# A change to a kernel

A Trainium2 kernel in raw Bass. Each change is traced through the code before it is run; then its result is given, and at the end why.

## The inputs

From the reference program:

~~~python
kernel_name = 'mk_lm_tower_d1_tok_ids768_r4_19dda6'
~~~

The reference program's inputs, by name, type and shape:

~~~text
x: int32 [8, 256]
L0_tok_embed_table: float32 [12565, 64]
L0_tok_proj_up: float32 [192, 64]
L0_attn_Wq: float32 [192, 192]
L0_attn_bq: float32 [192]
L0_attn_Wk: float32 [192, 192]
L0_attn_bk: float32 [192]
L0_attn_Wv: float32 [192, 192]
L0_attn_bv: float32 [192]
L0_ffn_Wg: float32 [192, 4]
L0_ffn_bg: float32 [4]
L0_ffn_We: float32 [4, 192, 4]
L0_ffn_be: float32 [4, 4]
L0_ffn_W1: float32 [4, 4, 192, 768]
L0_ffn_b1: float32 [4, 4, 768]
L0_ffn_W2: float32 [4, 4, 768, 192]
L0_ffn_b2: float32 [4, 4, 192]
L0_ffn_Wp: float32 [192, 192]
L0_ffn_bp: float32 [192]
L0_ffn_gamma: float32 [192]
L0_ffn_beta: float32 [192]
~~~

## The kernel

This version passes the check below. Parts that the changes do not touch are left out, as marked.

~~~python
from contextlib import ExitStack
import numpy as np
import concourse.bass as bass
from concourse import mybir
F32 = mybir.dt.float32
F16 = mybir.dt.float16
BF16 = mybir.dt.bfloat16
I32 = mybir.dt.int32
U32 = mybir.dt.uint32
ALU = mybir.AluOpType
ACT = mybir.ActivationFunctionType
AX = mybir.AxisListType
P = 128
EPS = 1e-5
def at_least(eng, sem, count):
    if isinstance(count, int) and count <= 0:
        return
    eng.wait_ge(sem, count)
def lm_tower(nc, x, table, proj, Wq, bq, Wk, bk, Wv, bv, Wg, bg, We, be, W1, b1, W2, b2, Wp, bp, gamma, beta, out):
    B, S = x.shape
    VOCAB, RANK = table.shape
    D = proj.shape[0]
    G, E = We.shape[0], We.shape[2]
    H = W1.shape[3]
    NT = B * S // P
    TOKENS = NT * P
    CB = S // P
    DR = D - P
    D1 = D + 1
    R1 = RANK + 1
    DL = D + 4 * (1 + G)
    EX = G * E
    K = 2
    HC = H // P
    C = 1 + G
    SLOTS = 4
    ROUNDS = -(-(K * TOKENS // P + EX - 1) // SLOTS)
    ST = ROUNDS * SLOTS
    STP = ST + 2 * SLOTS
    GROUP = 8
    OWN = 20
    LOWEST = -3.0e38
    LOAD1, LOAD2 = 48, 16
    DG = D // DR
    BUSY = 9
    LATE = 3
    EARLY = (B - LATE) * CB
    FULL = K * TOKENS // P // SLOTS
    AHEAD = (FULL + 1) * SLOTS - 1
    assert (CB, RANK, K) == (2, 64, 2) and HC * P == H and S == CB * P
    ROW = 2 * D
    HB = HC // 2
    x_rows = nc.dram_tensor("x_rows", [TOKENS, ROW], F32).ap()
    y_rows = nc.dram_tensor("y_rows", [K * TOKENS + SLOTS * P, D], F32).ap()
    with ExitStack() as ctx:
        def sb(name, shape, dt=F32):
            return ctx.enter_context(nc.sbuf_tensor(name, shape, dt))
        def sem(name):
            return ctx.enter_context(nc.semaphore(name))
        diff = sb("diff", [P, P])
        ident = sb("ident", [P, P])
        before = sb("before", [P, P], BF16)
# ... lines 63 to 76 left out
        PT = sb("PT", [P, CB, DL])
# ... lines 78 to 119 left out
        r4 = sb("r4", [P, NT * C])
        pmax = sb("pmax", [P, NT, C])
        lx_t, lg_t = (a[:, :, :].rearrange("p (i c) e -> p i c e", c=C) for a in (lx, lg))
        pg1 = sb("pg1", [P, NT, G])
        first = sb("first", [P, NT, C, 4])
        first_v = first[:, :, :, :].rearrange("p i c e -> p (i c) e")
        pmax_v = pmax[:, :, :].rearrange("p i c -> p (i c)")
# ... lines 127 to 129 left out
        second = sb("second", [P, NT, G])
        gmax2 = sb("gmax2", [P, NT])
# ... lines 132 to 134 left out
        wk = sb("wk", [P, K, NT])
# ... lines 136 to 153 left out
        tiles_used = sb("tiles_used", [1, 1], I32)
        steps_loaded = sb("steps_loaded", [1, 1], I32)
        place = sb("place", [P, NT, EX])
        placed = sb("placed", [P, K, NT, EX])
        slot_i = sb("slot_i", [P, K * NT], I32)
        slot_t = sb("slot_t", [P, 2, K * NT], I32)
        slot_p = sb("slot_p", [P, K * NT])
        inv = sb("inv", [P, 4, ST])
        token_of = sb("token_of", [P, STP], I32)
        dest_of = sb("dest_of", [P, ST], I32)
        mixw = sb("mixw", [P, NT, D + EX + 1])
        wsel = sb("wsel", [P, NT, EX])
        xg = [sb(f"xg{u}", [P, ROW]) for u in range(SLOTS)]
        xs = [sb(f"xs{u}", [P, DG, P]) for u in range(2)]
        W1_s = [sb(f"W1_s{u}", [P, DG, H // 2]) for u in range(SLOTS)]
        b1_s = [sb(f"b1_s{u}", [P, HC]) for u in range(SLOTS)]
        W2_s = [sb(f"W2_s{u}", [P, HC, D]) for u in range(SLOTS)]
        hT = [sb(f"hT{u}", [P, H]) for u in range(2)]
        yo = [sb(f"yo{u}", [P, D]) for u in range(SLOTS)]
        ys = sb("ys", [P, K, NT, D])
        room = ys[:, 0, :, :].rearrange("p i d -> p (i d)").bitcast(F16)
        hot_lane = room[:, 0:K * NT * P].rearrange("p (m l) -> p m l", l=P)
        hot_tile = room[:, K * NT * P:K * NT * (P + ST)].rearrange("p (m t) -> p m t", t=ST)
        stats_w = sb("stats_w", [P, 2, 8])
        ss3, ve3, sd3_s, rs3, tn3 = (sb(n, [P, NT]) for n in ("ss3", "ve3", "sd3_s", "rs3", "tn3"))
# ... lines 179 to 183 left out
        pA = [ctx.enter_context(nc.psum_tensor(f"pA{u}", [P, 1024], F32)) for u in range(2)]
        pX = [ctx.enter_context(nc.psum_tensor(f"pX{u}", [P, 512], F32)) for u in range(2)]
        pY = [ctx.enter_context(nc.psum_tensor(f"pY{u}", [P, 512], F32)) for u in range(2)]
        def units(v, j):
            return pA[v][:, 512 * (j // HB) + j % HB * P:512 * (j // HB) + (j % HB + 1) * P]
# ... lines 189 to 206 left out
        ps_tot = pX[1][:, 0:NT * EX].rearrange("p (e i) -> p e i", e=EX)
        ps_inv = pY[0][:, 0:ST]
        ps_expert_row = pY[1][0:1, 0:P]
        ps_experts = pY[1][0:1, 0:STP]
        def ps_y(i):
            banks = [pY[0], pY[1], pA[0][:, 0:512], pA[0][:, 512:1024], pA[1][:, 0:512], pA[1][:, 512:1024]]
            return banks[i // 2 % 6][:, i % 2 * D:(i % 2 + 1) * D]
        GROUPS = [(0, 4), (4, 8), (8, 12), (12, 14), (14, 16)]
        ROOT_AT = {hi + 4: (g, lo, hi) for g, (lo, hi) in enumerate(GROUPS)}
        ids_in = sem("ids_in")
        gathered = [sem(f"gathered{b}") for b in range(B)]
        proj_in, vkq_in, gate_in, tail_in, b2_in, b2p_in = (sem(n) for n in (
            "proj_in", "vkq_in", "gate_in", "tail_in", "b2_in", "b2p_in"))
        consts, idle_set, warm_set = sem("consts"), sem("idle_set"), sem("warm_set")
        dve_done = sem("dve_done")
# ... lines 222 to 241 left out
        hot, inv_mm, routed, pool_done, slots_known, ends_known, experts_known, proj_twice = (sem(n) for n in (
            "hot", "inv_mm", "routed", "pool_done", "slots_known", "ends_known", "experts_known", "proj_twice"))
        resid = sem("resid")
        pool_passed = sem("pool_passed")
        tok_in = [sem(f"tok_in{u}") for u in range(SLOTS)]
        w1_in = [sem(f"w1_in{u}") for u in range(SLOTS)]
        w2_in = [sem(f"w2_in{u}") for u in range(SLOTS)]
        sent = [sem(f"sent{u}") for u in range(SLOTS)]
        xs_mm, xs_ev, up_mm, gelu_done, down_mm, y_ev = (sem(n) for n in (
            "xs_mm", "xs_ev", "up_mm", "gelu_done", "down_mm", "y_ev"))
        w1_free, w2_free = sem("w1_free"), sem("w2_free")
        moe_done, y_half, pe_passed = sem("moe_done"), sem("y_half"), sem("pe_passed")
        ys_in = [sem(f"ys_in{b}") for b in range(B)]
        y1w, mix_done, mixT_mm, mixT_ev, proj_mm, fin_done, fin_out = (sem(n) for n in (
            "y1w", "mix_done", "mixT_mm", "mixT_ev", "proj_mm", "fin_done", "fin_out"))
        var3, sd3, squared, z_done, centred = (sem(n) for n in ("var3", "sd3", "squared", "z_done", "centred"))
        W1_e = W1.rearrange("g e d h -> (g e) d h")
        b1_e = b1.rearrange("g e h -> (g e) h")
        W2_e = W2.rearrange("g e (j p) d -> (g e) p j d", p=P)
        x_store = x_rows.rearrange("(p i) d -> p i d", i=NT)
        y_load = y_rows[0:K * TOKENS, :].rearrange("(k p i) d -> k p i d", k=K, i=NT)
        out_b = out.rearrange("b (p c) d -> b p c d", c=CB)
        STEPS = B + 3
        def stage(s, off):
            return 0 <= s - off < B
        def norms(s):
            return slice(0, 2 if stage(s, 3) else 1) if s < B else slice(3, 3 + LATE)
        def tiles_in_use(eng):
            eng.wait_ge(experts_known, 1)
            return eng.value_load(tiles_used[0:1, 0:1], min_val=FULL * SLOTS, max_val=ST)
        block = ctx.enter_context(nc.Block())
        @block.sync
        def _(sp):
# ... lines 275 to 296 left out
            for b in range(B):
                sp.wait_ge(x2_done, b + 1)
                rows = slice(CB * b, CB * b + CB)
                for twin in range(2):
                    sp.dma_start(x_store[:, rows, :].rearrange("p i (g n f) -> p i g n f", g=DG, n=2)[:, :, :, twin, :],
                                 x2[:, rows, :].rearrange("p i (g f) -> p i g f", g=DG)).then_inc(x2_out, 16)
            sp.wait_ge(b2p_ev, 1)
            sp.dma_start(Wp_r[DR:DR + EX, :], b2p[:, :]).then_inc(b2p_in, 16)
            sp.wait_ge(experts_known, 1)
            sp.wait_ge(runs_known, 1)
            def load_w1(e, u):
                for n in range(2):
                    sp.dma_start(W1_s[u][n * DR:(n + 1) * DR, :, :], W1_e[bass.ds(e, 1), :, n * H // 2:(n + 1) * H // 2].rearrange(
                        "a (g f) h -> (a f) g h", g=DG)).then_inc(w1_in[u], 16)
                with nc.allow_non_contiguous_dma(reason="one expert's bias in columns"):
                    sp.dma_start(b1_s[u][:, :], b1_e[bass.ds(e, 1), :].rearrange("a (j p) -> p (a j)", p=P)).then_inc(w1_in[u], 16)
            def load_w2(e, u):
                sp.dma_start(W2_s[u][:, :, :], W2_e[bass.ds(e, 1)].rearrange("a p j d -> (a p) j d")).then_inc(w2_in[u], 16)
            for t in range(SLOTS):
                if t > 1:
                    sp.wait_ge(pool_passed, t)
                e = sp.value_load(expert[0:1, bass.ds(t, 1)], min_val=0, max_val=EX - 1)
                load_w1(e, t)
                if t == 1:
                    sp.wait_ge(pool_passed, t)
                load_w2(e, t)
            def renew(t, v, free):
                new = sp.value_load(expert[0:1, bass.ds(t, 1)], min_val=0, max_val=EX - 1)
                old = sp.value_load(expert[0:1, bass.ds(t - SLOTS, 1)], min_val=0, max_val=EX - 1)
                sp.wait_ge(gelu_done, free)
                sp.sem_inc(w1_free, 1)
                with sp.If(new != old):
                    load_w1(new, v)
                    sp.wait_ge(down_mm, free)
                    sp.sem_inc(w2_free, 1)
                    load_w2(new, v)
                with sp.Else():
                    sp.sem_inc(w1_in[v], LOAD1)
                    sp.wait_ge(down_mm, free)
                    sp.sem_inc(w2_in[v], LOAD2)
            def body(t, u):
                renew(t + SLOTS - 1, (u + SLOTS - 1) % SLOTS, t)
# ... lines 339 to 352 left out
            for u in range(SLOTS):
                sp.wait_ge(sent[u], (used + (SLOTS - 1 - u)) // SLOTS * 16)
            sp.sem_inc(moe_done, 1)
            for b in range(B):
                sp.dma_start(ys[:, :, CB * b:CB * b + CB, :].rearrange("p k i d -> p k (i d)"),
                             y_load[:, :, CB * b:CB * b + CB, :].rearrange("k p i d -> p k (i d)")).then_inc(ys_in[b], 16)
            for b in range(B):
                sp.wait_ge(fin_done, b + 1)
                sp.dma_start(out_b[b], fin[:, CB * b:CB * b + CB, :]).then_inc(fin_out, 16)
            sp.wait_ge(fin_out, 16 * B)
        @block.gpsimd
        def _(pool):
# ... lines 365 to 368 left out
            for i in range(NT):
                pool.indirect_dma_start(emb[:, i, :], None, table, bass.IndirectOffsetOnAxis(
                    ap=ids[:, i:i + 1].bitcast(U32), axis=0)).then_inc(gathered[i // CB], 16)
            pool.iota(lane[:, :], [[1, P]], base=0, channel_multiplier=0, **iota).then_inc(consts, 1)
            pool.iota(rank4[:, :], [[-1, G]], base=G, channel_multiplier=0, **iota).then_inc(consts, 1)
            pool.iota(fill[:, :], [[-1, SLOTS - 1]], base=SLOTS - 1, channel_multiplier=0, **iota).then_inc(consts, 1)
            pool.iota(row_id[:, 0, :], [[1, NT]], base=1, channel_multiplier=NT, **iota).then_inc(consts, 1)
            pool.iota(row_id[:, 1, :], [[-1, NT]], base=-1, channel_multiplier=-NT, **iota).then_inc(consts, 1)
            pool.iota(dump[:, :, :], [[0, ROUNDS], [P, SLOTS]], base=K * TOKENS, channel_multiplier=1, **iota).then_inc(consts, 1)
            pool.memset(token_of[:, ST:STP], 0).then_inc(consts, 1)
            for i in range(NT):
                if i % CB == 0:
# ... lines 381 to 388 left out
            def linked(ins):
                steps[0] += 1
                ins.then_inc(pool_done, 1)
                pool.wait_ge(pool_done, steps[0])
# ... lines 393 to 400 left out
            while width:
                into = past[:, 0:width] if width > 1 else expert_f[:, :]
                linked(pool.tensor_tensor(into, past[:, 0:width], past[:, width:2 * width], ALU.add))
                width //= 2
            pool.tensor_scalar(expert_f[:, :], expert_f[:, :], float(EX - 1), None, ALU.min).then_inc(experts_counted, 1)
            pool.wait_ge(tokens_known, 1)
            pool.wait_ge(x2_out, 32 * B)
            def gather(t):
                u = t % SLOTS
                at_least(pool, xs_mm, t - SLOTS + 1)
                pool.indirect_dma_start(xg[u][:, :], None, x_rows, bass.IndirectOffsetOnAxis(
                    ap=token_of[:, t:t + 1].bitcast(U32), axis=0)).then_inc(tok_in[u], 16)
            def scatter(t):
                u = t % SLOTS
                pool.wait_ge(y_ev, t + 1)
                pool.indirect_dma_start(y_rows, bass.IndirectOffsetOnAxis(
                    ap=dest_of[:, t:t + 1].bitcast(U32), axis=0), yo[u][:, :], None).then_inc(sent[u], 16)
            for t in range(SLOTS):
                gather(t)
                pool.sem_inc(pool_passed, 1)
            pool.wait_ge(tail_in, 48)
            pool.wait_ge(x2_done, B)
            pool.wait_ge(routed, 1)
            used = tiles_in_use(pool)
            loaded = pool.value_load(steps_loaded[0:1, 0:1], min_val=AHEAD, max_val=ST)
            gather(SLOTS)
            gather(SLOTS + 1)
            for t in range(ST):
                ahead = t + SLOTS + 2
                if ahead < FULL * SLOTS + 2:
                    gather(ahead)
                elif ahead < ST + 2:
                    with pool.If(used > ahead - 2):
                        gather(ahead)
                if t < FULL * SLOTS:
                    scatter(t)
                else:
                    with pool.If(used > t):
                        scatter(t)
                if SLOTS <= t < SLOTS + NT:
                    pool.tensor_tensor(h2[:, t - SLOTS, :], h2[:, t - SLOTS, :], bet[:, :], ALU.add).then_inc(resid, 1)
            for u in range(SLOTS):
                pool.wait_ge(w2_in[u], (loaded + (SLOTS - 1 - u)) // SLOTS * LOAD2)
                pool.wait_ge(tok_in[u], (used + (SLOTS + 1 - u)) // SLOTS * 16)
        @block.scalar
        def _(act):
            def copy(dst, src, s=None):
                ins = nc.scalar.activation(dst, src, ACT.Copy)
                if s is not None:
                    ins.then_inc(s, 1)
            loads = [0]
            def load_table(function):
                loads[0] += 1
                nc.scalar.activation(idle[:, loads[0]:loads[0] + 1], idle[:, 0:1], function)
            def exponentials(lo, hi):
                act.wait_ge(lg_ready, 1 if lo == 0 else 2)
                nc.scalar.activation(lg[:, C * lo:C * hi, :], lx[:, C * lo:C * hi, :], ACT.Exp).then_inc(lg_exp, 1)
            act.wait_ge(projT_mm, 1)
            act.wait_ge(zeros, 1)
# ... lines 460 to 466 left out
            def low_turned(b):
                act.wait_ge(low_mm, b + 1)
                copy(lowT[:, b, :], ps_low, low_ev)
            def roots(s, count):
                act.wait_ge(var12, count)
                nc.scalar.activation(sd[:, norms(s), :], ve[:, norms(s), :], ACT.Sqrt).then_inc(sd12, 1)
            low_turned(0)
            for s in range(STEPS):
# ... lines 475 to 505 left out
                if s == 1:
# ... lines 507 to 510 left out
                    act.wait_ge(M1_mm, 1)
                    nc.scalar.activation(M1T[0:R1, :], ps_m1, ACT.Copy, scale=float(D) ** -0.5).then_inc(M1_ev, 1)
                    act.wait_ge(gates_mm, 1)
                    copy(M2[0:R1, D:DL], ps_M2g, M2_ev)
# ... lines 515 to 540 left out
            def body(t, u, loads):
                v = u % 2
                act.wait_ge(up_mm, t + 1)
                at_least(act, down_mm, t - 1)
                act.wait_ge(w1_in[u], loads)
                for j in range(HC):
                    ins = nc.scalar.activation(hT[v][:, j * P:(j + 1) * P], units(v, j), ACT.Gelu, bias=b1_s[u][:, j:j + 1])
                ins.then_inc(gelu_done, 1)
            for u in range(SLOTS):
                body(u, u, LOAD1)
            with act.Fori(1, FULL) as i:
                for u in range(SLOTS):
                    body(i * SLOTS + u, u, LOAD1 * (i + 1))
            used = tiles_in_use(act)
            with act.Fori(FULL, ROUNDS) as i:
                for u in range(SLOTS):
                    with act.If(used > i * SLOTS + u):
                        body(i * SLOTS + u, u, LOAD1 * (i + 1))
            load_table(ACT.Sqrt)
            def scaled(i):
                act.wait_ge(ys_in[i // CB], 16)
                nc.scalar.activation(ys[:, 0, i, :], ys[:, 0, i, :], ACT.Copy, scale=wk[:, 0, i:i + 1]).then_inc(y1w, 1)
            def turned_mix(j):
                act.wait_ge(mixT_mm, j + 1)
                at_least(act, proj_mm, j - 1)
                copy(mixT_m[:, j % 2, :], pX[j % 2][:, 0:P])
                copy(mixT_r[:, j % 2, :], pX[j % 2][0:DR + EX + 1, P:2 * P], mixT_ev)
            def square(i):
                act.wait_ge(proj_mm, i // 2 * 2 + 2)
                nc.scalar.activation(ys[:, 1, i, :], ps_y(i), ACT.Square, accum_out=ss3[:, i:i + 1]).then_inc(squared, 1)
            for i in range(NT + 5):
                if i in ROOT_AT:
                    g, lo, hi = ROOT_AT[i]
                    act.wait_ge(var3, g + 1)
                    nc.scalar.activation(sd3_s[:, lo:hi], ve3[:, lo:hi], ACT.Sqrt).then_inc(sd3, 1)
                if i < NT:
                    scaled(i)
                if 2 <= i < NT + 2:
                    turned_mix(i - 2)
                if 4 <= i < NT + 4:
                    square(i - 4)
        @block.vector
        def _(dve):
            made = [0]
            def link(ins):
                made[0] += 1
                ins.then_inc(dve_done, 1)
                dve.wait_ge(dve_done, made[0])
            nc.vector.memset(warm[:, :], 1.0).then_inc(warm_set, 1)
            for buffer in (PcT, PT, M1T, M2, lT, gram, gv, bb):
                ins = nc.vector.memset(buffer[:], 0.0)
            ins.then_inc(zeros, 1)
            nc.vector.memset(ones[:, :], 1.0)
            nc.vector.memset(carry[:, :, :], 1.0)
            nc.vector.memset(unit[:, :], 1.0)
            nc.vector.memset(idle[:, :], 1.0).then_inc(idle_set, 1)
            nc.vector.memset(mixw[:, :, D + EX:D + EX + 1], 1.0)
            nc.vector.memset(mean_w[:, :], 1.0 / D)
            link(nc.vector.memset(lh[:, :, :, RANK:R1], 1.0))
            nc.vector.memset(carry[:, :, 0:1], 0.0)
            dve.wait_ge(consts, 1)
            nc.vector.tensor_scalar(ident[:, :], diff[:, :], 0.0, None, ALU.is_equal).then_inc(masks, 1)
            dve.wait_ge(proj_in, 16)
            nc.vector.tensor_copy(proj_s[:, :, 1, :], proj_s[:, :, 0, :]).then_inc(proj_twice, 1)
            nc.vector.tensor_scalar(before[:, :], diff[:, :], 0.0, -1.0, ALU.is_gt, ALU.add).then_inc(masks, 1)
            dve.wait_ge(consts, 2)
            nc.vector.tensor_scalar(step_i[:, 1:2], step_i[:, 0:1], 2, None, ALU.arith_shift_right)
# ... lines 608 to 622 left out
            dve.wait_ge(vkq_in, 112)
            nc.vector.tensor_copy(vkqc[:, :, :, RANK:R1], vkq[:, :, :, D:D1]).then_inc(kq_bias, 1)
            def root_input(n, ready):
                nc.vector.tensor_scalar(ve[:, n, :], mv[:, n, :, 1], EPS, 0.25, ALU.add, ALU.mult).then_inc(ready, 1)
            def newton(n):
                link(nc.vector.tensor_tensor(tn[:, n, :], rs[:, n, :], ve[:, n, :], ALU.mult))
                return nc.vector.tensor_tensor(tn[:, n, :], tn[:, n, :], sd[:, n, :], ALU.add)
            def inverse_root(n, root, count):
                dve.wait_ge(root, count)
                link(nc.vector.reciprocal(rs[:, n, :], sd[:, n, :]))
                link(newton(n))
                link(nc.vector.reciprocal(rs[:, n, :], tn[:, n, :]))
            V = nc.vector
            def exponents(lo, hi, n):
                rows = slice(C * lo, C * hi)
                N = C * (hi - lo)
                lg_v = lg[:, rows, :].rearrange("p (i c) e -> p i (c e)", c=C)
                link(V.tensor_tensor(lg_v, raw[:, lo:hi, :], rs2[:, lo:hi].unsqueeze(2).to_broadcast([P, hi - lo, 4 * C]), ALU.mult))
                link(V.tensor_tensor(lg_v, lg_v, gate_b[:, :, :].rearrange("p c e -> p (c e)").unsqueeze(1).to_broadcast(
                    [P, hi - lo, 4 * C]), ALU.add))
                link(V.tensor_reduce(r4[:, rows], lg[:, rows, :], AX.X, ALU.max))
                V.tensor_tensor(lx[:, rows, :], lg[:, rows, :], r4[:, rows].unsqueeze(2).to_broadcast([P, N, 4]),
                                ALU.subtract).then_inc(lg_ready, 1)
            def top(chosen, best, prob, n, keys, kbest):
                link(V.tensor_reduce(best, prob, AX.X, ALU.max))
                link(V.tensor_tensor(chosen, prob, best.unsqueeze(2).to_broadcast([P, n, 4]), ALU.is_equal))
                link(V.tensor_tensor(keys, chosen, rank4[:, :].unsqueeze(1).to_broadcast([P, n, 4]), ALU.mult))
                link(V.tensor_reduce(kbest, keys, AX.X, ALU.max))
                return V.tensor_tensor(chosen, keys, kbest.unsqueeze(2).to_broadcast([P, n, 4]), ALU.is_equal)
            def pick(lo, hi):
                rows, tiles, n = slice(C * lo, C * hi), slice(lo, hi), hi - lo
                N = C * n
                dve.wait_ge(lg_ready, 1 if lo == 0 else 2)
                link(V.scalar_tensor_tensor(out=key[:, rows, :], in0=lx[:, rows, :], scalar=0.0,
                                            in1=rank4[:, :].unsqueeze(1).to_broadcast([P, N, 4]),
# ... lines 658 to 752 left out
            pairs = [P, SLOTS - 1, K * NT]
            def one_hots(hots, numbers, lo, hi):
                shape = [P, hi - lo, hots.shape[2]]
                return V.tensor_tensor(hots[:, lo:hi, :], lane[:, 0:shape[2]].unsqueeze(1).to_broadcast(shape),
                                       numbers[:, lo:hi].unsqueeze(2).to_broadcast(shape), ALU.is_equal)
            def hot_lanes(lo, hi):
                one_hots(hot_lane, slot_h, lo, hi).then_inc(hot, hi - lo)
            link(V.tensor_tensor(beyond[:, :, :], slot_p[:, :].unsqueeze(1).to_broadcast(pairs),
                                 run_end[:, :].unsqueeze(2).to_broadcast(pairs), ALU.is_ge))
# ... lines 762 to 764 left out
            dve.wait_ge(pos_step, 1)
            V.tensor_reduce(moved[:, :], beyond[:, :, :].rearrange("p k m -> p m k"), AX.X, ALU.add).then_inc(pos_step, 1)
            dve.wait_ge(pos_step, 2)
            V.scalar_tensor_tensor(out=step_h[:, :], in0=slot_p[:, :], scalar=float(SLOTS), in1=moved[:, :],
# ... lines 769 to 775 left out
            dve.wait_ge(hot_own, K * NT // GROUP)
            V.tensor_tensor(hot_tile[:, OWN:K * NT, :], hot_tile[:, OWN:K * NT, :],
                            row_id[:, :, :].rearrange("p k i -> p (k i)")[:, OWN:K * NT].unsqueeze(2).to_broadcast(
                                [P, K * NT - OWN, ST]), ALU.mult).then_inc(hot_late, 1)
            for lo in range(2 * GROUP, K * NT, GROUP // 2):
                hot_lanes(lo, lo + GROUP // 2)
            dve.wait_ge(inv_mm, 1)
            V.tensor_scalar(inv[:, 0, :], ps_inv, 0.0, float(TOKENS), ALU.is_lt, ALU.mult)
            link(V.tensor_scalar(inv[:, 1, :], ps_inv, -1.0, None, ALU.mult))
            link(V.tensor_tensor(inv[:, 1, :], inv[:, 1, :], ps_inv, ALU.max))
            V.tensor_scalar(token_of[:, 0:ST], inv[:, 1, :], -1.0, 0.0, ALU.add, ALU.max).then_inc(tokens_known, 1)
            V.tensor_scalar(inv[:, 2, :], inv[:, 1, :], 0.5, None, ALU.is_gt)
            link(V.tensor_tensor(inv[:, 3, :], inv[:, 1, :], inv[:, 0, :], ALU.add))
            spare = dump[:, :, :].rearrange("p a b -> p (a b)")
            link(V.scalar_tensor_tensor(out=inv[:, 3, :], in0=inv[:, 3, :], scalar=-1.0, in1=spare,
                                        op0=ALU.add, op1=ALU.subtract))
            link(V.tensor_tensor(inv[:, 3, :], inv[:, 3, :], inv[:, 2, :], ALU.mult))
            V.tensor_tensor(dest_of[:, :], inv[:, 3, :], spare, ALU.add).then_inc(routed, 1)
            def turned(t, v):
                dve.wait_ge(xs_mm, t + 1)
                at_least(dve, up_mm, t - 1)
                for n in range(2):
                    ins = V.tensor_copy(xs[v][:, :, n * DR:(n + 1) * DR], pX[n][:, 0:D].rearrange("p (g t) -> p g t", g=DG))
                ins.then_inc(xs_ev, 1)
            turned(0, 0)
            link(V.reciprocal(pmax_v, r4[:, :]))
            link(V.tensor_tensor(pg1[:, :, :], second[:, :, :], lg_t[:, :, 0, :], ALU.mult))
            link(V.tensor_reduce(gmax2[:, :], pg1[:, :, :], AX.X, ALU.add))
            link(V.tensor_tensor(gmax2[:, :], gmax2[:, :], pmax[:, :, 0], ALU.mult))
            for k, (group, gw) in enumerate(((first[:, :, 0, :], pmax[:, :, 0]), (second[:, :, :], gmax2[:, :]))):
                link(V.tensor_tensor(wg_[:, :, :], group, pmax[:, :, 1:C], ALU.mult))
                link(V.tensor_reduce(wk[:, k, :], wg_[:, :, :], AX.X, ALU.add))
                link(V.tensor_tensor(wk[:, k, :], wk[:, k, :], gw, ALU.mult))
            turned(1, 1)
            for k in range(K):
                V.tensor_tensor(placed[:, k, :, :], sel[:, k, :, :],
                                wk[:, k, :].unsqueeze(2).to_broadcast([P, NT, EX]), ALU.mult)
            link(V.tensor_copy(wsel[:, :, :], sel[:, 0, :, :]))
            link(V.tensor_tensor(mixw[:, :, D:D + EX], placed[:, 0, :, :], placed[:, 1, :, :], ALU.add))
            def body(t, u, i):
                v = u % 2
                turned(t + 2, v)
                dve.wait_ge(down_mm, t + 1)
                at_least(dve, sent[u], 16 * i)
                V.tensor_copy(yo[u][:, :], pY[0][:, 0:D]).then_inc(y_half, 1)
                dve.wait_ge(y_half, t + 1)
                V.tensor_tensor(yo[u][:, :], pY[1][:, 0:D], yo[u][:, :], ALU.add).then_inc(y_ev, 1)
            for u in range(SLOTS):
                body(u, u, 0)
            dve.wait_ge(b2p_in, 16)
            weights = ((0, Wp_m[:, :], slice(0, P)), (1, Wp_r[:, :], slice(0, DR + EX + 1)))
            for n, w, rows in weights:
                ins = V.bn_stats(stats_w[rows, n, 0:6], w)
            link(ins)
            for n, w, rows in weights:
                ins = V.bn_aggr(stats_w[rows, n, 6:8], stats_w[rows, n, 0:6])
            link(ins)
# ... lines 833 to 835 left out
            with dve.Fori(1, FULL) as i:
                for u in range(SLOTS):
                    body(i * SLOTS + u, u, i)
            used = tiles_in_use(dve)
            with dve.Fori(FULL, ROUNDS) as i:
                for u in range(SLOTS):
                    with dve.If(used > i * SLOTS + u):
                        body(i * SLOTS + u, u, i)
            dve.wait_ge(resid, NT)
            def mix(i):
                dve.wait_ge(y1w, i + 1)
                V.scalar_tensor_tensor(out=mixw[:, i, 0:D], in0=ys[:, 1, i, :], scalar=wk[:, 1, i:i + 1],
                                       in1=ys[:, 0, i, :], op0=ALU.mult, op1=ALU.add).then_inc(mix_done, 1)
            def scaled_down(i):
                dve.wait_ge(proj_mm, i + 1)
                V.scalar_tensor_tensor(out=fin[:, i, :], in0=ps_y(i), scalar=rs3[:, i:i + 1], in1=gam[:, :],
                                       op0=ALU.mult, op1=ALU.mult).then_inc(z_done, 1)
                if i % CB == CB - 1:
                    tiles = slice(i + 1 - CB, i + 1)
                    dve.wait_ge(z_done, i + 1)
                    V.tensor_tensor(fin[:, tiles, :], fin[:, tiles, :], h2[:, tiles, :], ALU.add).then_inc(fin_done, 1)
            pending = []
            for i in range(NT + 5):
                if i in ROOT_AT:
                    g, lo, hi = ROOT_AT[i]
                    dve.wait_ge(squared, hi)
                    V.tensor_scalar(ve3[:, lo:hi], ss3[:, lo:hi], 0.25 / D, 0.25 * EPS, ALU.mult, ALU.add).then_inc(var3, 1)
                if i < NT:
                    mix(i)
                for j in pending[0:2 if i >= NT else 1]:
                    scaled_down(j)
                pending = pending[2 if i >= NT else 1:]
                if i in ROOT_AT:
                    dve.wait_ge(sd3, g + 1)
                    link(V.reciprocal(rs3[:, lo:hi], sd3_s[:, lo:hi]))
                    link(V.tensor_tensor(tn3[:, lo:hi], rs3[:, lo:hi], ve3[:, lo:hi], ALU.mult))
                    link(V.tensor_tensor(tn3[:, lo:hi], tn3[:, lo:hi], sd3_s[:, lo:hi], ALU.add))
                    link(V.reciprocal(rs3[:, lo:hi], tn3[:, lo:hi]))
                    pending = pending + list(range(lo, hi))
            for j in pending:
                scaled_down(j)
        @block.tensor
        def _(pe):
            def two(out_ap, m_l, m_r, r_l, r_r):
                pe.matmul(out_ap, m_l, r_l, start=True, stop=False)
                return pe.matmul(out_ap, m_r, r_r, start=False, stop=True)
            def fill_idle(count, tile):
                for _ in range(count):
                    pe.matmul(pX[0][:, 0:P], tile, tile, start=True, stop=True)
            pe.wait_ge(warm_set, 1)
# ... lines 886 to 911 left out
            def halves(out_ap, lhsT, rhs):
                for c in range(2):
                    mm = pe.matmul(out_ap, lhsT(c), rhs(c), start=(c == 0), stop=(c == 1))
                return mm
# ... lines 916 to 931 left out
            def low_turn(b):
                pe.wait_ge(gathered[b], 16 * CB)
                at_least(pe, low_ev, b)
                pe.transpose(ps_low, emb[:, CB * b:CB * b + CB, :].rearrange("p c r -> p (c r)"),
                             ident[:, :]).then_inc(low_mm, 1)
# ... lines 937 to 1003 left out
            for m in range(K * NT):
                pe.wait_ge(hot, (m // (GROUP // 2) + 1) * (GROUP // 2) if m >= 2 * GROUP else (m // GROUP + 1) * GROUP)
                if m < OWN:
                    pe.wait_ge(hot_row, m // 4 + 1)
                else:
                    pe.wait_ge(hot_late, 1)
                mm = pe.matmul(ps_inv, hot_lane[:, m, :], hot_tile[:, m, :], start=(m == 0), stop=(m == K * NT - 1))
            mm.then_inc(inv_mm, 1)
            def keep_busy(scratch):
                for _ in range(BUSY):
                    pe.matmul(scratch, ident[:, :], ident[:, :], start=True, stop=True)
            keep_busy(pA[1][:, 0:P])
            half_rows = [slice(n * DR, (n + 1) * DR) for n in range(2)]
            def turn(t, u, loads):
                pe.wait_ge(tok_in[u], loads)
                at_least(pe, xs_ev, t)
                pe.sem_inc(pe_passed, 1)
                for g in range(DG):
                    for n, rows in enumerate(half_rows):
                        mm = pe.transpose(pX[n][:, g * DR:(g + 1) * DR], xg[u][rows, g * P:(g + 1) * P], ident[rows, rows])
                mm.then_inc(xs_mm, 1)
            def up(t, u, loads):
                v = u % 2
                pe.wait_ge(xs_ev, t + 1)
                pe.wait_ge(w1_in[u], loads)
                at_least(pe, gelu_done, t - 1)
                pe.sem_inc(pe_passed, 1)
                for g in range(DG):
                    for j in range(HB):
                        for n, rows in enumerate(half_rows):
                            mm = pe.matmul(units(v, n * HB + j), W1_s[u][rows, g, j * P:(j + 1) * P], xs[v][rows, g, :],
                                           start=(g == 0 and j == 0), stop=(g == DG - 1), skip_group_check=True)
                mm.then_inc(up_mm, 1)
            def down(t, u, loads):
                v = u % 2
                pe.wait_ge(w2_in[u], loads)
                pe.wait_ge(gelu_done, t + 1)
                at_least(pe, y_ev, t)
                pe.sem_inc(pe_passed, 1)
                for j in range(HC):
                    for n, rows in enumerate(half_rows):
                        mm = pe.matmul(pY[n][:, 0:D], hT[v][rows, j * P:(j + 1) * P], W2_s[u][rows, j, :],
                                       start=(j == 0), stop=(j == HC - 1))
                mm.then_inc(down_mm, 1)
# ... lines 1048 to 1050 left out
            def next_up(t, u, i):
                up(t + 1, (u + 1) % SLOTS, LOAD1 * (i + (2 if u == SLOTS - 1 else 1)))
            def next_turn(t, u, i):
                turn(t + 2, (u + 2) % SLOTS, 16 * (i + (2 if u >= SLOTS - 2 else 1)))
            def body(t, u, i):
                next_turn(t, u, i)
                next_up(t, u, i)
                down(t, u, LOAD2 * (i + 1))
            for u in range(SLOTS):
                body(u, u, 0)
            with pe.Fori(1, FULL) as i:
                for u in range(SLOTS):
                    body(i * SLOTS + u, u, i)
            used = tiles_in_use(pe)
            with pe.Fori(FULL, ROUNDS) as i:
                for u in range(SLOTS):
                    with pe.If(used > i * SLOTS + u):
                        next_turn(i * SLOTS + u, u, i)
                        with pe.If(used > i * SLOTS + u + 1):
                            next_up(i * SLOTS + u, u, i)
                        down(i * SLOTS + u, u, LOAD2 * (i + 1))
            pe.wait_ge(moe_done, 1)
            keep_busy(pA[1][:, 0:P])
            for i in range(NT + 1):
                if i < NT:
                    pe.wait_ge(mix_done, i + 1)
                    at_least(pe, mixT_ev, i - 1)
                    pe.transpose(pX[i % 2][:, 0:P], mixw[:, i, 0:P], ident[:, :])
                    pe.transpose(pX[i % 2][0:DR + EX + 1, P:2 * P], mixw[:, i, P:D + EX + 1], ident[:, :]).then_inc(mixT_mm, 1)
                if i >= 1:
                    j = i - 1
                    if j == 0:
                        pe.wait_ge(centred, 1)
                    pe.wait_ge(mixT_ev, j + 1)
                    at_least(pe, z_done, j // 2 * 2 - 10)
                    two(ps_y(j), mixT_m[:, j % 2, :], mixT_r[:, j % 2, :], Wp_m[:, :], Wp_r[:, :]).then_inc(proj_mm, 1)
_INS = ["x", "L0_tok_embed_table", "L0_tok_proj_up", "L0_attn_Wq", "L0_attn_bq", "L0_attn_Wk", "L0_attn_bk", "L0_attn_Wv",
        "L0_attn_bv", "L0_ffn_Wg", "L0_ffn_bg", "L0_ffn_We", "L0_ffn_be", "L0_ffn_W1", "L0_ffn_b1", "L0_ffn_W2",
        "L0_ffn_b2", "L0_ffn_Wp", "L0_ffn_bp", "L0_ffn_gamma", "L0_ffn_beta"]
def kernel(**inputs):
# ... lines 1091 to 1094 left out
    for name in _INS:
        a = np.ascontiguousarray(inputs[name])
        arrays[f"in_{name}_dram"] = a
        args.append(nc.dram_tensor(f"in_{name}_dram", a.shape, mybir.dt.from_np(a.dtype), kind="ExternalInput").ap())
    shape = (*inputs["x"].shape, inputs["L0_tok_proj_up"].shape[0])
    out = nc.dram_tensor("out_0_dram", shape, F32, kind="ExternalOutput").ap()
# ... lines 1101 to 1104 left out
~~~

## The check

Each version is built for the chip and then run in the instruction-level simulator with its race detector on. The run must end, and the outputs must be finite and agree with the reference within bounds. A version can fail by a data race, a semaphore race, a deadlock, NaN or inf, wrong values, a read of memory that it has not written, or a refusal by the build. The simulator fills memory that was never written with NaN and refuses most reads of bytes that still belong to an earlier tile.

## Change 1, to the kernel above

~~~diff
--- before.py
+++ after.py
@@ -52,6 +52,7 @@
     HB = HC // 2
     x_rows = nc.dram_tensor("x_rows", [TOKENS, ROW], F32).ap()
     y_rows = nc.dram_tensor("y_rows", [K * TOKENS + SLOTS * P, D], F32).ap()
+    w_rows = nc.dram_tensor("w_rows", [K * TOKENS, 1], F32).ap()
     with ExitStack() as ctx:
         def sb(name, shape, dt=F32):
             return ctx.enter_context(nc.sbuf_tensor(name, shape, dt))
@@ -161,6 +162,9 @@
         inv = sb("inv", [P, 4, ST])
         token_of = sb("token_of", [P, STP], I32)
         dest_of = sb("dest_of", [P, ST], I32)
+        weight_of = sb("weight_of", [P, ST], I32)
+        wt = sb("wt", [P, SLOTS])
+        root_eps = sb("root_eps", [P, 1])
         mixw = sb("mixw", [P, NT, D + EX + 1])
         wsel = sb("wsel", [P, NT, EX])
         xg = [sb(f"xg{u}", [P, ROW]) for u in range(SLOTS)]
@@ -212,7 +216,7 @@
             banks = [pY[0], pY[1], pA[0][:, 0:512], pA[0][:, 512:1024], pA[1][:, 0:512], pA[1][:, 512:1024]]
             return banks[i // 2 % 6][:, i % 2 * D:(i % 2 + 1) * D]
         GROUPS = [(0, 4), (4, 8), (8, 12), (12, 14), (14, 16)]
-        ROOT_AT = {hi + 4: (g, lo, hi) for g, (lo, hi) in enumerate(GROUPS)}
+        ROOT_AT = {hi + 2: (g, lo, hi) for g, (lo, hi) in enumerate(GROUPS)}
         ids_in = sem("ids_in")
         gathered = [sem(f"gathered{b}") for b in range(B)]
         proj_in, vkq_in, gate_in, tail_in, b2_in, b2p_in = (sem(n) for n in (
@@ -245,6 +249,8 @@
         pool_passed = sem("pool_passed")
         tok_in = [sem(f"tok_in{u}") for u in range(SLOTS)]
         w1_in = [sem(f"w1_in{u}") for u in range(SLOTS)]
+        wk_known, w_out = sem("wk_known"), sem("w_out")
+        wt_in = [sem(f"wt_in{u}") for u in range(SLOTS)]
         w2_in = [sem(f"w2_in{u}") for u in range(SLOTS)]
         sent = [sem(f"sent{u}") for u in range(SLOTS)]
         xs_mm, xs_ev, up_mm, gelu_done, down_mm, y_ev = (sem(n) for n in (
@@ -252,13 +258,14 @@
         w1_free, w2_free = sem("w1_free"), sem("w2_free")
         moe_done, y_half, pe_passed = sem("moe_done"), sem("y_half"), sem("pe_passed")
         ys_in = [sem(f"ys_in{b}") for b in range(B)]
-        y1w, mix_done, mixT_mm, mixT_ev, proj_mm, fin_done, fin_out = (sem(n) for n in (
-            "y1w", "mix_done", "mixT_mm", "mixT_ev", "proj_mm", "fin_done", "fin_out"))
+        mix_done, mixT_mm, mixT_ev, proj_mm, fin_done, fin_out = (sem(n) for n in (
+            "mix_done", "mixT_mm", "mixT_ev", "proj_mm", "fin_done", "fin_out"))
         var3, sd3, squared, z_done, centred = (sem(n) for n in ("var3", "sd3", "squared", "z_done", "centred"))
         W1_e = W1.rearrange("g e d h -> (g e) d h")
         b1_e = b1.rearrange("g e h -> (g e) h")
         W2_e = W2.rearrange("g e (j p) d -> (g e) p j d", p=P)
         x_store = x_rows.rearrange("(p i) d -> p i d", i=NT)
+        w_store = w_rows.rearrange("(k p i) o -> p k (i o)", k=K, i=NT)
         y_load = y_rows[0:K * TOKENS, :].rearrange("(k p i) d -> k p i d", k=K, i=NT)
         out_b = out.rearrange("b (p c) d -> b p c d", c=CB)
         STEPS = B + 3
@@ -320,6 +327,10 @@
                 if t == 1:
                     sp.wait_ge(pool_passed, t)
                 load_w2(e, t)
+                if t == SLOTS - 2:
+                    with nc.allow_non_contiguous_dma(reason="64-byte rows of weights"):
+                        sp.wait_ge(wk_known, 1)
+                        sp.dma_start(w_store, wk[:, :, :]).then_inc(w_out, 16)
             def renew(t, v, free):
                 new = sp.value_load(expert[0:1, bass.ds(t, 1)], min_val=0, max_val=EX - 1)
                 old = sp.value_load(expert[0:1, bass.ds(t - SLOTS, 1)], min_val=0, max_val=EX - 1)
@@ -423,7 +434,14 @@
             pool.wait_ge(routed, 1)
             used = tiles_in_use(pool)
             loaded = pool.value_load(steps_loaded[0:1, 0:1], min_val=AHEAD, max_val=ST)
+            def fetch_weight(t):
+                u = t % SLOTS
+                pool.indirect_dma_start(wt[:, u:u + 1], None, w_rows, bass.IndirectOffsetOnAxis(
+                    ap=weight_of[:, t:t + 1].bitcast(U32), axis=0)).then_inc(wt_in[u], 16)
             gather(SLOTS)
+            pool.wait_ge(w_out, 16)
+            for t in range(SLOTS):
+                fetch_weight(t)
             gather(SLOTS + 1)
             for t in range(ST):
                 ahead = t + SLOTS + 2
@@ -437,6 +455,11 @@
                 else:
                     with pool.If(used > t):
                         scatter(t)
+                if t + SLOTS < FULL * SLOTS:
+                    fetch_weight(t + SLOTS)
+                elif t + SLOTS < ST:
+                    with pool.If(used > t + SLOTS):
+                        fetch_weight(t + SLOTS)
                 if SLOTS <= t < SLOTS + NT:
                     pool.tensor_tensor(h2[:, t - SLOTS, :], h2[:, t - SLOTS, :], bet[:, :], ALU.add).then_inc(resid, 1)
             for u in range(SLOTS):
@@ -557,9 +580,6 @@
                     with act.If(used > i * SLOTS + u):
                         body(i * SLOTS + u, u, LOAD1 * (i + 1))
             load_table(ACT.Sqrt)
-            def scaled(i):
-                act.wait_ge(ys_in[i // CB], 16)
-                nc.scalar.activation(ys[:, 0, i, :], ys[:, 0, i, :], ACT.Copy, scale=wk[:, 0, i:i + 1]).then_inc(y1w, 1)
             def turned_mix(j):
                 act.wait_ge(mixT_mm, j + 1)
                 at_least(act, proj_mm, j - 1)
@@ -568,17 +588,16 @@
             def square(i):
                 act.wait_ge(proj_mm, i // 2 * 2 + 2)
                 nc.scalar.activation(ys[:, 1, i, :], ps_y(i), ACT.Square, accum_out=ss3[:, i:i + 1]).then_inc(squared, 1)
-            for i in range(NT + 5):
+            for i in range(NT + 3):
+                if i < NT:
+                    turned_mix(i)
                 if i in ROOT_AT:
                     g, lo, hi = ROOT_AT[i]
-                    act.wait_ge(var3, g + 1)
-                    nc.scalar.activation(sd3_s[:, lo:hi], ve3[:, lo:hi], ACT.Sqrt).then_inc(sd3, 1)
-                if i < NT:
-                    scaled(i)
+                    act.wait_ge(squared, hi)
+                    nc.scalar.activation(sd3_s[:, lo:hi], ss3[:, lo:hi], ACT.Sqrt, bias=root_eps[:, 0:1],
+                                         scale=0.25 / D).then_inc(sd3, 1)
                 if 2 <= i < NT + 2:
-                    turned_mix(i - 2)
-                if 4 <= i < NT + 4:
-                    square(i - 4)
+                    square(i - 2)
         @block.vector
         def _(dve):
             made = [0]
@@ -593,6 +612,7 @@
             nc.vector.memset(ones[:, :], 1.0)
             nc.vector.memset(carry[:, :, :], 1.0)
             nc.vector.memset(unit[:, :], 1.0)
+            nc.vector.memset(root_eps[:, :], 0.25 * EPS)
             nc.vector.memset(idle[:, :], 1.0).then_inc(idle_set, 1)
             nc.vector.memset(mixw[:, :, D + EX:D + EX + 1], 1.0)
             nc.vector.memset(mean_w[:, :], 1.0 / D)
@@ -779,6 +799,10 @@
                                 [P, K * NT - OWN, ST]), ALU.mult).then_inc(hot_late, 1)
             for lo in range(2 * GROUP, K * NT, GROUP // 2):
                 hot_lanes(lo, lo + GROUP // 2)
+            link(V.reciprocal(pmax_v, r4[:, :]))
+            link(V.tensor_tensor(pg1[:, :, :], second[:, :, :], lg_t[:, :, 0, :], ALU.mult))
+            link(V.tensor_reduce(gmax2[:, :], pg1[:, :, :], AX.X, ALU.add))
+            link(V.tensor_tensor(gmax2[:, :], gmax2[:, :], pmax[:, :, 0], ALU.mult))
             dve.wait_ge(inv_mm, 1)
             V.tensor_scalar(inv[:, 0, :], ps_inv, 0.0, float(TOKENS), ALU.is_lt, ALU.mult)
             link(V.tensor_scalar(inv[:, 1, :], ps_inv, -1.0, None, ALU.mult))
@@ -786,6 +810,7 @@
             V.tensor_scalar(token_of[:, 0:ST], inv[:, 1, :], -1.0, 0.0, ALU.add, ALU.max).then_inc(tokens_known, 1)
             V.tensor_scalar(inv[:, 2, :], inv[:, 1, :], 0.5, None, ALU.is_gt)
             link(V.tensor_tensor(inv[:, 3, :], inv[:, 1, :], inv[:, 0, :], ALU.add))
+            V.tensor_scalar(weight_of[:, :], inv[:, 3, :], -1.0, 0.0, ALU.add, ALU.max)
             spare = dump[:, :, :].rearrange("p a b -> p (a b)")
             link(V.scalar_tensor_tensor(out=inv[:, 3, :], in0=inv[:, 3, :], scalar=-1.0, in1=spare,
                                         op0=ALU.add, op1=ALU.subtract))
@@ -798,14 +823,11 @@
                     ins = V.tensor_copy(xs[v][:, :, n * DR:(n + 1) * DR], pX[n][:, 0:D].rearrange("p (g t) -> p g t", g=DG))
                 ins.then_inc(xs_ev, 1)
             turned(0, 0)
-            link(V.reciprocal(pmax_v, r4[:, :]))
-            link(V.tensor_tensor(pg1[:, :, :], second[:, :, :], lg_t[:, :, 0, :], ALU.mult))
-            link(V.tensor_reduce(gmax2[:, :], pg1[:, :, :], AX.X, ALU.add))
-            link(V.tensor_tensor(gmax2[:, :], gmax2[:, :], pmax[:, :, 0], ALU.mult))
             for k, (group, gw) in enumerate(((first[:, :, 0, :], pmax[:, :, 0]), (second[:, :, :], gmax2[:, :]))):
                 link(V.tensor_tensor(wg_[:, :, :], group, pmax[:, :, 1:C], ALU.mult))
                 link(V.tensor_reduce(wk[:, k, :], wg_[:, :, :], AX.X, ALU.add))
                 link(V.tensor_tensor(wk[:, k, :], wk[:, k, :], gw, ALU.mult))
+            dve.sem_inc(wk_known, 1)
             turned(1, 1)
             for k in range(K):
                 V.tensor_tensor(placed[:, k, :, :], sel[:, k, :, :],
@@ -817,9 +839,11 @@
                 turned(t + 2, v)
                 dve.wait_ge(down_mm, t + 1)
                 at_least(dve, sent[u], 16 * i)
-                V.tensor_copy(yo[u][:, :], pY[0][:, 0:D]).then_inc(y_half, 1)
+                dve.wait_ge(wt_in[u], 16 * (i + 1))
+                V.tensor_scalar(yo[u][:, :], pY[0][:, 0:D], wt[:, u:u + 1], None, ALU.mult).then_inc(y_half, 1)
                 dve.wait_ge(y_half, t + 1)
-                V.tensor_tensor(yo[u][:, :], pY[1][:, 0:D], yo[u][:, :], ALU.add).then_inc(y_ev, 1)
+                V.scalar_tensor_tensor(out=yo[u][:, :], in0=pY[1][:, 0:D], scalar=wt[:, u:u + 1], in1=yo[u][:, :],
+                                       op0=ALU.mult, op1=ALU.add).then_inc(y_ev, 1)
             for u in range(SLOTS):
                 body(u, u, 0)
             dve.wait_ge(b2p_in, 16)
@@ -842,10 +866,10 @@
                     with dve.If(used > i * SLOTS + u):
                         body(i * SLOTS + u, u, i)
             dve.wait_ge(resid, NT)
-            def mix(i):
-                dve.wait_ge(y1w, i + 1)
-                V.scalar_tensor_tensor(out=mixw[:, i, 0:D], in0=ys[:, 1, i, :], scalar=wk[:, 1, i:i + 1],
-                                       in1=ys[:, 0, i, :], op0=ALU.mult, op1=ALU.add).then_inc(mix_done, 1)
+            def mix(b):
+                tiles = slice(CB * b, CB * b + CB)
+                dve.wait_ge(ys_in[b], 16)
+                V.tensor_tensor(mixw[:, tiles, 0:D], ys[:, 0, tiles, :], ys[:, 1, tiles, :], ALU.add).then_inc(mix_done, CB)
             def scaled_down(i):
                 dve.wait_ge(proj_mm, i + 1)
                 V.scalar_tensor_tensor(out=fin[:, i, :], in0=ps_y(i), scalar=rs3[:, i:i + 1], in1=gam[:, :],
@@ -854,25 +878,31 @@
                     tiles = slice(i + 1 - CB, i + 1)
                     dve.wait_ge(z_done, i + 1)
                     V.tensor_tensor(fin[:, tiles, :], fin[:, tiles, :], h2[:, tiles, :], ALU.add).then_inc(fin_done, 1)
-            pending = []
-            for i in range(NT + 5):
-                if i in ROOT_AT:
-                    g, lo, hi = ROOT_AT[i]
-                    dve.wait_ge(squared, hi)
-                    V.tensor_scalar(ve3[:, lo:hi], ss3[:, lo:hi], 0.25 / D, 0.25 * EPS, ALU.mult, ALU.add).then_inc(var3, 1)
-                if i < NT:
-                    mix(i)
-                for j in pending[0:2 if i >= NT else 1]:
+            def roots_of(g, lo, hi, older):
+                tiles = slice(lo, hi)
+                dve.wait_ge(squared, hi)
+                link(V.tensor_scalar(ve3[:, tiles], ss3[:, tiles], 0.25 / D, 0.25 * EPS, ALU.mult, ALU.add))
+                for j in older[0:2]:
                     scaled_down(j)
-                pending = pending[2 if i >= NT else 1:]
-                if i in ROOT_AT:
-                    dve.wait_ge(sd3, g + 1)
-                    link(V.reciprocal(rs3[:, lo:hi], sd3_s[:, lo:hi]))
-                    link(V.tensor_tensor(tn3[:, lo:hi], rs3[:, lo:hi], ve3[:, lo:hi], ALU.mult))
-                    link(V.tensor_tensor(tn3[:, lo:hi], tn3[:, lo:hi], sd3_s[:, lo:hi], ALU.add))
-                    link(V.reciprocal(rs3[:, lo:hi], tn3[:, lo:hi]))
-                    pending = pending + list(range(lo, hi))
-            for j in pending:
+                dve.wait_ge(sd3, g + 1)
+                link(V.reciprocal(rs3[:, tiles], sd3_s[:, tiles]))
+                for j in older[2:3]:
+                    scaled_down(j)
+                link(V.tensor_tensor(tn3[:, tiles], rs3[:, tiles], ve3[:, tiles], ALU.mult))
+                for j in older[3:4]:
+                    scaled_down(j)
+                link(V.tensor_tensor(tn3[:, tiles], tn3[:, tiles], sd3_s[:, tiles], ALU.add))
+                link(V.reciprocal(rs3[:, tiles], tn3[:, tiles]))
+            mix(0)
+            mix(1)
+            older = range(0)
+            for g, (lo, hi) in enumerate(GROUPS):
+                if g < 3:
+                    mix(hi // CB)
+                    mix(hi // CB + 1)
+                roots_of(g, lo, hi, older)
+                older = range(lo, hi)
+            for j in older:
                 scaled_down(j)
         @block.tensor
         def _(pe):
@@ -1009,8 +1039,8 @@
                     pe.wait_ge(hot_late, 1)
                 mm = pe.matmul(ps_inv, hot_lane[:, m, :], hot_tile[:, m, :], start=(m == 0), stop=(m == K * NT - 1))
             mm.then_inc(inv_mm, 1)
-            def keep_busy(scratch):
-                for _ in range(BUSY):
+            def keep_busy(scratch, count=BUSY):
+                for _ in range(count):
                     pe.matmul(scratch, ident[:, :], ident[:, :], start=True, stop=True)
             keep_busy(pA[1][:, 0:P])
             half_rows = [slice(n * DR, (n + 1) * DR) for n in range(2)]
@@ -1069,8 +1099,9 @@
                         with pe.If(used > i * SLOTS + u + 1):
                             next_up(i * SLOTS + u, u, i)
                         down(i * SLOTS + u, u, LOAD2 * (i + 1))
-            pe.wait_ge(moe_done, 1)
-            keep_busy(pA[1][:, 0:P])
+                    with pe.Else():
+                        keep_busy(pA[1][:, 0:P], 2)
+            keep_busy(pA[1][:, 0:P], 3 * BUSY)
             for i in range(NT + 1):
                 if i < NT:
                     pe.wait_ge(mix_done, i + 1)
~~~

### Trace

1. Hunks in order.
 - New DRAM `w_rows` [K*TOKENS,1]; new SBUF `weight_of`, `wt`, `root_eps`.
 - `ROOT_AT` keys move from hi+4 to hi+2.
 - Semaphores `wk_known`, `w_out`, `wt_in[u]` added; `y1w` dropped; `w_store` view added.
 - SP: store of `wk` after tile 2's loads.
 - Pool: wait on `w_out`, `fetch_weight` for tiles 0..3, then after each scatter.
 - ACT: `scaled` removed, tail loop shifted, Sqrt now reads `ss3` with a bias pointer.
 - DVE: memset of `root_eps`; pmax/gmax2 block moved up; `weight_of` computed; `wk_known` raised; evictions multiply by `wt`; `mix` per batch; new root loop.
 - PE: `keep_busy` count, an `Else`, the `moe_done` wait removed.

2. Constants. `GROUPS` ends at 16, so NT=16, TOKENS=2048, B=8. The two halves of DR rows and D=P+DR fit DR=64, D=192, DG=3. FULL=32//4=8. ST depends on EX, but the guards use names only.

3. Does `weight_of` hold legal indices? `inv[:, 3, :]` is abs value plus TOKENS where the sign is negative, so the row's y index plus one. Minus 1, max 0 gives 0..4095 for real rows and 0 for empty ones. `w_rows` has 4096 rows. Index k*2048+p*16+i matches `"(k p i) o -> p k (i o)"` and `row_id` (base 1, multiplier NT). In bounds, correct row.

4. Is the write to `weight_of` ordered? Its input comes from a `link`ed instruction. The next instruction overwrites `inv[:, 3, :]` in place with no wait: a write after read. The Trainium skill's VectorE page says the next op does not start until the pipe empties, and warns only that this does not make read-after-write visible; the input is consumed by then. Pool reads `weight_of` after `routed`, which follows two further `link` waits. Closed.

5. Moved block. `pmax_v`, `pg1`, `gmax2` need `r4`, `second`, `lg_t`. `pick` is partly left out, but the lines crossed (`inv`, `token_of`, `turned(0, 0)`) write none of these names. The four moved lines keep their links. Nothing lost.

6. Does `dve.sem_inc(wk_known, 1)` run too early? A sequencer increment is no completion signal by itself, but the preceding `link` made DVE wait on `dve_done` for the last `wk` write. Both k rows are complete. SP waits 1, then stores all 128x2x16 values; `w_out` reaches 16; Pool waits 16. Every row of `w_rows` is written before any gather.

7. Can that new wait cycle? SP stops at t=2 until `wk_known`, which needs `turned(0, 0)`, hence `xs_mm` 1, hence `tok_in[0]`. Pool's gathers 0..3 need `x2_out` 256, `tokens_known` and ids, and SP issued the x2 stores earlier. Tile 3's weights wait behind it, but `xs_mm` 1 does not need them. Pool's `gather(SLOTS)` needs `xs_mm` 1. `gather(5)` needs `xs_mm` 2, from DVE's `xs_ev` 1. The start of PE's pipeline (lines 1048 to 1050) is left out. No printed edge returns to SP.

8. `wt_in` counts. Tile t=4i+u is fetch i+1 of slot u, and DVE waits `16 * (i + 1)`: first trip 16, i=5 gives 96. Pool fetches t+4 unconditionally below 32, then under `used > t + SLOTS`; DVE uses the same test per tile. Equal counts for any `used` from 32 to ST. In the last trip no fetch is beyond `used`, and DVE waits for each.

9. Is `wt[:, u]` overwritten while read? `fetch_weight(t + SLOTS)` follows `scatter(t)`, whose `y_ev >= t+1` comes from the second reader. The first reader is covered by `y_half`. If `scatter(t)` is skipped (used<=t), the fetch is skipped too. One DMA per semaphore is in flight. Closed.

10. Operand legality. `V.tensor_scalar(yo, pY[0], wt[:, u:u+1], ...)` has one PSUM tensor; the pointer scalar does not count. `scalar_tensor_tensor` has PSUM in0, SBUF in1. It reads `yo` after `y_half`. The indirect DMA has shape [P,1] from rows of one element; slow small descriptors, but each moves a full contiguous run. Added SBUF is a few hundred bytes a partition.

11. Values. Each y row carries its weight, then `ys[:, 0]+ys[:, 1]`, equal to the former w0*y0+w1*y1. Padding rows take weight row 0, finite, and go to dump rows.

12. ACT tail. i=6 runs g0: `squared >= 4`; squares 0..3 ran at i=2..5. i=10, 14, 16, 18 need 8, 12, 14, 16, all issued by i-1. The range is NT+3=19, so i=18 is included. `root_eps` was set in DVE's opening and later DVE increments reach ACT many times. bias 0.25*EPS, scale 0.25/D equals `ve3`. `square(i)` overwrites `ys[:, 1, i, :]` after `proj_mm`, which follows `mix_done`, so `mix` has read it.

13. DVE and PE tail as a cycle question. mix(0), mix(1) give `mix_done` 4; g0 adds mix(2), mix(3) for 8 before waiting `squared` 4. square(3) at i=5 follows turned_mix(5), needing `mix_done` 6. `sd3` 1 at i=6 needs 7. Met. g1 adds to 12; `sd3` 2 at i=10 needs `mix_done` 11. g2 adds mix(6), mix(7): 16; `sd3` 3 at i=14 needs `mixT_mm` 15 and `proj_mm` 13, j=12 needing `z_done` 2, supplied in g1. j=14 needs 4, also from g1. g3 and g4 then need only these. Older lists cover 0..3, 4..7, 8..11, 12..13, then 14, 15: all in order, so the pair sums and `fin_done` reach 8.

14. PSUM reuse. Tile 12 takes bank pY[0] after `z_done` 2; squares 0, 1 finished since scaled_down(0) follows `squared` 8. Squares wait for both tiles of a bank, so PE does not write beside an ACT read.

15. Removed `moe_done` wait: what protected pA[1], pX, pY? Each `down(t)` waits `gelu_done >= t+1`, so after the last one ACT has left pA; `next_up` is not issued past `used`. The `Else` runs only for t>=used, hence after it, and sits directly after its `If`. pX and pY are next written after `mix_done`, raised by DVE after all its evictions. `moe_done` is incremented without a waiter; harmless. Closed.

16. The riskiest new access is the `wt` refill, closed by `pool.wait_ge(y_ev, t + 1)`; next is PE's early write to pA[1], closed by `pe.wait_ge(gelu_done, t + 1)`. No fault was found; the remaining doubt is the builder's view of the four-byte indirect gather and the left-out lines. The forecast is a pass.

Verdict before the run: it passes the check (chance of passing: 84 in 100).

### Result

The version passed the check. It also gave the right result on a Trainium2 chip.

## Why change 1 passed

A near version deadlocked:

~~~text
DeadlockException: Deadlock detected!
simulate(): machine quiescent with 6 timeline(s) still parked — deadlock:
  The program has branches, so an instruction said to be still to come may never run.
  Core 0: PE is stuck at I-4414 (EventSemaphore, just before kernel.py:1108): mix_done (Sem228) is 12 and must be >= 13. Everything found on this core that adds to it has run; DVE I-3082 (TensorTensor, kernel.py:872) is the last in program order.
  Core 0: SP is stuck at I-916 (DMACopy, kernel.py:372): fin_done (Sem232) is 2 and must be >= 3. DVE I-3115 (TensorTensor, kernel.py:880) would add 1, but comes 4 instructions after I-3108, where DVE is stuck; 5 more instructions would add to it.
[cut]
~~~

From that version to this one:

~~~diff
--- before.py
+++ after.py
@@ -898,6 +898,7 @@
             older = range(0)
             for g, (lo, hi) in enumerate(GROUPS):
-                for b in range(hi // CB, min(hi // CB + 2, B)) if hi <= 8 else ():
-                    mix(b)
+                if g < 3:
+                    mix(hi // CB)
+                    mix(hi // CB + 1)
                 roots_of(g, lo, hi, older)
                 older = range(lo, hi)
~~~

The place most easily broken is the DVE tail, where `mix` is now issued by hand between waits on `squared`. `GROUPS` ends at 4, 8, 12, 14, 16. `mix(0)` and `mix(1)` raise `mix_done` to 4; `if g < 3:` with `mix(hi // CB)` and `mix(hi // CB + 1)` adds batches 2 and 3, 4 and 5, 6 and 7, reaching 8, 12 and 16, each before `dve.wait_ge(squared, hi)`.

The near version's `if hi <= 8` admits only 4 and 8. It never calls `mix(6)` or `mix(7)`, so the count stays at 12. That matches the message: PE wants `mix_done` 13, and I-3082 is the last adder in program order.

PE runs projection j=11 only after transposing tile 12, so `proj_mm` stays at 11. ACT's `turned_mix(12)` wants `mixT_mm` 13, and `square(10)` sits behind it, so `squared` stays at 10. The third group wants 12; I-3108 is likely that wait. Group two's pass over tiles 0 to 3 accounts for `fin_done` 2.

The deciding rule comes from the code: every count waited for must be raised by instructions that do not sit behind that wait.

The trace in hindsight. Step 13 decided it: "g2 adds mix(6), mix(7): 16", before the wait on `squared`. Its counts recompute correctly: 7 for `sd3` 1, 11 for `sd3` 2, and `z_done` 2 and 4 from group two. Step 16 ranked the `wt` refill as riskiest; the near run points to the `mix` schedule, which step 13 had already closed.

Step 4 is false in "the next op does not start until the pipe empties": the VectorE page adds that an op that is not held starts earlier. The pass supports `weight_of` in the simulator but does not prove that reason.

Steps 5 and 7 touch left-out lines. The result settles step 16's doubt about the builder and the four-byte gather.

To carry over. When a per-tile loop is replaced by producer calls placed between waits, list which batches each trip's guard admits. Then check that the total reaches the consumer's last count, and that each batch is issued before the producer's own wait that depends on it.
